# Late block-table and overlap arithmetic on the vector engine: pacing across the expert-phase ticks

A Trainium2 kernel in raw Bass, reviewed for correctness before it was run.

## The reference

~~~python
import numpy as np
import jax
import jax.numpy as jnp
def _softmax(x, axis=-1):
    return jax.nn.softmax(x, axis=axis)
def _gelu(x):
    return jax.nn.gelu(x, approximate=True)
def _silu(x):
    return jax.nn.silu(x)
def _sigmoid(x):
    return jax.nn.sigmoid(x)
def _layernorm(x, axis=-1, eps=1e-05):
    m = jnp.mean(x, axis=axis, keepdims=True)
    v = jnp.var(x, axis=axis, keepdims=True)
    return (x - m) / jnp.sqrt(v + eps)
def _scatter_add(tgt, idx, src, axis=0):
    return tgt.at[idx].add(src)
def _segment_sum(src, seg, n):
    return jax.ops.segment_sum(src, seg, n)
kernel_name = 'mk_xattn_ffn_d1_seqx_r4_d671fd'
def setup_inputs(seed: int=0):
    np.random.seed(seed)
    _w = jnp.asarray
    def _rec_inputs():
        import jax
        import jax.numpy as jnp
        _rk = jax.random.key(seed)
        x = -0.000125 + 0.9999 * jax.random.normal(jax.random.fold_in(_rk, 1), (64, 128, 512), jnp.float32)
        _lenS = 128 - jax.random.randint(jax.random.fold_in(_rk, 7), (64,), 0, max(1, 128 // 4) + 1, jnp.int32)
        _lenS2 = 128 - jax.random.randint(jax.random.fold_in(_rk, 8), (64,), 0, max(1, 128 // 4) + 1, jnp.int32)
        _ctx_2048P = jax.random.normal(jax.random.fold_in(_rk, 11), (64, 16, 512), jnp.float32)
        _ctx_2048c = jax.random.dirichlet(jax.random.fold_in(_rk, 511), 0.3 * jnp.ones((16,), jnp.float32), (64, 128))
        _ctx_2048t = jnp.einsum('bsk,bkd->bsd', _ctx_2048c, _ctx_2048P)
        _ctx_2048t = _ctx_2048t * jax.lax.rsqrt(jnp.mean(jnp.square(_ctx_2048t)) + 1e-12) * 0.953939
        ctx_2048 = -0.000514642 + 1.00011 * (_ctx_2048t + 0.3 * jax.random.normal(jax.random.fold_in(_rk, 611), (64, 128, 512), jnp.float32))
        _validS = jnp.arange(128)[None, :] < _lenS[:, None]
        _validS2 = jnp.arange(128)[None, :] < _lenS2[:, None]
        _causal = jnp.tril(jnp.ones((128, 128), dtype=bool))
        mask_BxS2_bk0 = jnp.logical_not(jnp.broadcast_to(_validS2[:, :], (64, 128)))
        return (x, ctx_2048, mask_BxS2_bk0)
    x, ctx_2048, mask_BxS2_bk0 = _rec_inputs()
    def _L0_xattn_setup():
        import jax, jax.numpy as jnp
        import numpy as np
        key = jax.random.key(seed)
        k1, k2, k3 = jax.random.split(key, 3)
        B, S, D, M = (8, 512, 512, 128)
        hidden_states = jax.random.normal(k1, (B, S, D), dtype=jnp.float32)
        memory_tokens = jax.random.normal(k2, (B, M, D), dtype=jnp.float32)
        memory_mask = jax.random.randint(k3, (B, M), 0, 2).astype(jnp.bool_)
        return {'hidden_states': hidden_states, 'memory_tokens': memory_tokens, 'memory_mask': memory_mask}
    _L0_xattn_all = _L0_xattn_setup()
    _L0_xattn_in = {k: v for k, v in _L0_xattn_all.items() if k in ()}
    del _L0_xattn_all
    def _L0_ffn_setup():
        import jax, jax.numpy as jnp
        import numpy as np
        B, S, H = (4, 512, 512)
        E = 8
        F = H // E
        TOPK = 2
        LORA_R = 16
        LORA_SCALE = 1.0
        key = jax.random.key(seed)
        ks = jax.random.split(key, 7)
        x = jax.random.normal(ks[0], (B, S, H), dtype=jnp.float32)
        G = jax.random.normal(ks[1], (H, E), dtype=jnp.float32)
        gate_w = jax.random.normal(ks[2], (E, F, H), dtype=jnp.float32) * np.float32(np.sqrt(2.0 / H))
        up_w = jax.random.normal(ks[3], (E, F, H), dtype=jnp.float32) * np.float32(np.sqrt(2.0 / H))
        down_w = jax.random.normal(ks[4], (E, H, F), dtype=jnp.float32) * np.float32(np.sqrt(2.0 / F))
        lora_A = jax.random.normal(ks[5], (E, LORA_R, H), dtype=jnp.float32) * np.float32(np.sqrt(2.0 / H))
        lora_B = jax.random.normal(ks[6], (E, H, LORA_R), dtype=jnp.float32) * np.float32(np.sqrt(2.0 / LORA_R))
        return {'x': x, 'G': G, 'gate_w': gate_w, 'up_w': up_w, 'down_w': down_w, 'lora_A': lora_A, 'lora_B': lora_B}
    _L0_ffn_all = _L0_ffn_setup()
    _L0_ffn_in = {k: v for k, v in _L0_ffn_all.items() if k in ('G', 'gate_w', 'up_w', 'down_w', 'lora_A', 'lora_B')}
    del _L0_ffn_all
    return {'x': x, 'ctx_2048': ctx_2048, 'mask_BxS2_bk0': mask_BxS2_bk0, 'L0_ffn_G': _L0_ffn_in['G'], 'L0_ffn_gate_w': _L0_ffn_in['gate_w'], 'L0_ffn_up_w': _L0_ffn_in['up_w'], 'L0_ffn_down_w': _L0_ffn_in['down_w'], 'L0_ffn_lora_A': _L0_ffn_in['lora_A'], 'L0_ffn_lora_B': _L0_ffn_in['lora_B']}
def reference(x, ctx_2048, mask_BxS2_bk0, L0_ffn_G, L0_ffn_gate_w, L0_ffn_up_w, L0_ffn_down_w, L0_ffn_lora_A, L0_ffn_lora_B):
    import jax
    import jax.numpy as jnp
    def _L0_xattn_ref(hidden_states, memory_tokens, memory_mask):
        import jax, jax.numpy as jnp
        import numpy as np
        B, S, D = hidden_states.shape
        scale = 1.0 / jnp.sqrt(jnp.asarray(D, hidden_states.dtype))
        scores = jnp.einsum('bsd,bmd->bsm', hidden_states, memory_tokens) * scale
        neg_inf = jnp.asarray(-1e+30, scores.dtype)
        scores = jnp.where(memory_mask[:, None, :], scores, neg_inf)
        attn = jax.nn.softmax(scores, axis=-1)
        readout = jnp.einsum('bsm,bmd->bsd', attn, memory_tokens)
        valid_b = jnp.any(memory_mask, axis=-1)
        out = jnp.where(valid_b[:, None, None], readout, jnp.zeros_like(readout))
        return out
    def _L0_ffn_ref(x, G, gate_w, up_w, down_w, lora_A, lora_B):
        import jax, jax.numpy as jnp
        import numpy as np
        B, S, H = (4, 512, 512)
        E = 8
        F = H // E
        TOPK = 2
        LORA_R = 16
        LORA_SCALE = 1.0
        scores = jax.nn.softmax(jnp.einsum('bsh,he->bse', x, G), axis=-1)
        value, indices = jax.lax.top_k(scores, TOPK)
        onehot = jax.nn.one_hot(indices, E, dtype=value.dtype)
        w = jnp.einsum('bsk,bske->bse', value, onehot)
        gate = jax.nn.silu(jnp.einsum('bsh,efh->bsef', x, gate_w))
        up = jnp.einsum('bsh,efh->bsef', x, up_w)
        gated = gate * up
        out = jnp.einsum('bsef,bse,ehf->bsh', gated, w, down_w)
        lr = jnp.einsum('bsh,erh->bser', x, lora_A)
        out = out + LORA_SCALE * jnp.einsum('bser,bse,ehr->bsh', lr, w, lora_B)
        return out
    x = x + _L0_xattn_ref(_layernorm(x, axis=-1), ctx_2048, mask_BxS2_bk0)
    x = x + _L0_ffn_ref(_layernorm(x, axis=-1), L0_ffn_G, L0_ffn_gate_w, L0_ffn_up_w, L0_ffn_down_w, L0_ffn_lora_A, L0_ffn_lora_B)
    return x
_drawn_inputs = setup_inputs
def setup_inputs(seed=0):
    import zlib
    import numpy as np
    out = dict(_drawn_inputs(seed))
    spreads = {}
    factors = {}
    for name, (base, spread) in spreads.items():
        noise = np.random.default_rng([zlib.crc32(name.encode()), seed]).standard_normal(out[name].shape)
        drawn = base * np.exp(spread * noise) if base else spread * noise
        out[name] = jnp.asarray(drawn.astype(out[name].dtype))
    for name, factor in factors.items():
        out[name] = (out[name] * factor).astype(out[name].dtype)
    return out
~~~

## The kernel before

This version passed the check below.

Parts that the change does not touch are left out, as marked.

~~~python
from contextlib import ExitStack
import numpy as np
import concourse.bass as bass
from concourse import mybir
F32 = mybir.dt.float32
F32R = mybir.dt.float32r
BF16 = mybir.dt.bfloat16
I32 = mybir.dt.int32
U32 = mybir.dt.uint32
U8 = mybir.dt.uint8
ALU = mybir.AluOpType
ACT = mybir.ActivationFunctionType
AX = mybir.AxisListType
B, S, D = 64, 128, 512
P = 128
KD = D // P
E, FE, R = 8, 64, 16
TOK = B * S
EPS = 1e-5
BIG = 1e30
SCALE = 1.0 / np.sqrt(float(D))
TB = 4
NB = B // TB
EP = E - 1
REGION = TOK + 2 * P
PADS = [REGION * e + P for e in range(EP)]
FIRST = [at + P for at in PADS]
NOWHERE = EP * REGION
ROWS = NOWHERE + P
XW, SHIFT, RSTD, W1, ROW1, W2, ROW2, TOKEN = 520, 512, 513, 514, 515, 516, 517, 518
ZW = D + XW
NQ = TOK // P + EP - 1
GU = 2 * FE + R
WE = KD * GU
Q = FE // 2
KG = 3 * Q
assert 2 * R == Q
BA = 11
KA = TB * BA - (EP - 1)
COVER = TB * BA + 2 * EP
KEPT = 64
GB, EB = 4, 3
assert E <= 1 << EB
GROUPS = [range(at, min(at + GB, hi)) for lo, hi in ((0, KA), (KA, NQ)) for at in range(lo, hi, GB)]
EARLY_GROUPS = -(-KA // GB)
assert COVER <= NQ
GP = 32
SEG = 3 * E
SWEEP = B + 2
WARM = 44, 12
TICKS = 2 * NQ + 3
TALLY, EARLY_TABLE = TB * BA + 4, TB * BA + 10
RANKED, SHARED, PACE, TABLE, SKIP = 1, 5, 3, 27, 34
RX, RC, RE = 11, 6, 16
assert RC % 2 == 0
CG, CT = D, D + E
CW = CT + KD * (S + E)
RO, RS = 9, 12
RI = RO + RS
IDENT, BEFORE, BASE, ROW0, LAST0, IOTA, NEXT, PART, SIGN, LOW, IDS, STRIPS, PACK = np.cumsum(
    [0, P, P, 2 * E, 2 * E, 2 * E, E, SEG, 1, 1, 1, TB, 2 * E]).tolist()
NCONST = PACK + len(GROUPS)
def xattn_moe(nc, x, cc, mask, wg, dn, g, consts, out):
    with ExitStack() as stack:
        def sb_of(held, name, shape, dt=F32):
            return held.enter_context(nc.sbuf_tensor(name, [P] + shape, dt))
        def sb(name, shape, dt=F32):
            return sb_of(stack, name, shape, dt)
        def sem(name):
            return stack.enter_context(nc.semaphore(name))
        def bank(name):
            return stack.enter_context(nc.psum_tensor(name, [P, 512], F32))
        bank0, bank1, bank2, bank3 = (bank(f"bank{i}") for i in range(4))
        rd_ps = [stack.enter_context(nc.psum_tensor(f"rd{i}", [P, 1024], F32)) for i in range(2)]
        RD, RG = 256, 768
        xT_ps, sc_ps, pT_ps, rt_ps = bank0, bank1, bank2, bank3
        GMEAN, TABLES, OVER, PROD, STRIP = 128, (64, 256), 448, 0, 256
# ... lines 78 to 83 left out
        g_strip, g_parts = sb("g_strip", [KD, GP]), sb("g_parts", [S])
        const_sb = sb("const_sb", [NCONST])
        ident = const_sb[:, IDENT:IDENT + P]
        before, after, ones, tile_of = sb("before", [P], BF16), sb("after", [P], BF16), sb("ones", [P], BF16), sb("tile_of", [B], BF16)
        base = sb("base", [2 * E], BF16)
# ... lines 89 to 95 left out
        Z = 16
        counts, filled, n_blocks = sb("counts", [2, E], I32), sb("filled", [2, E], I32), sb("n_blocks", [2, E], I32)
        left_i, total127, filled128 = sb("left_i", [2, E], I32), sb("total127", [2, E]), sb("filled128", [2, E])
        n_left, scan = sb("n_left", [2, E]), [sb(f"scan{i}", [2, Z + SEG]) for i in range(2)]
        starts, past, picked = sb("starts", [2, SEG + 1]), sb("past", [2, SEG]), sb("picked", [2, SEG])
        row_at, jump, jumps = sb("row_at", [2, SEG + 1]), sb("jump", [2, SEG]), sb("jumps", [2])
        bounds, over = sb("bounds", [2, SEG + 1]), sb("over", [2])
        lanes, skip = sb("lanes", [2, COVER - KA], BF16), sb("skip", [2, COVER - KA], I32)
        expert, table, first_row = sb("expert", [2]), sb("table", [4]), sb("first_row", [2, NQ], I32)
        packed = sb("packed", [2, len(GROUPS)], I32)
        with ExitStack() as sweep:
# ... lines 107 to 129 left out
        x1_rows = nc.dram_tensor("x1_rows", (ROWS, XW), F32).ap()
        z_rows = nc.dram_tensor("z_rows", (ROWS, ZW), F32).ap()
# ... lines 132 to 152 left out
        x1_scattered = [sem(f"x1_scattered{i}") for i in range(RE // TB)]
        total_done, tab_set, tab_step, table_ready, tabT_done, tabT_ready = map(
            sem, ("total_done", "tab_set", "tab_step", "table_ready", "tabT_done", "tabT_ready"))
        lanes_done, skip_ready = sem("lanes_done"), sem("skip_ready")
        padded = [sem(f"padded{k}") for k in range(2)]
# ... lines 158 to 169 left out
        def early_group(n):
            return next(i for i, (lo, hi) in enumerate(early) if n < hi)
        def read_ahead(t):
            return {0: [], 1: [4, 5], 2: [6, 7], 3: [8, 9]}.get(t, [t + 6] if t + 6 < B else [])
        def in_sweep(t, stage):
            return 0 <= t - stage < B
        def blocks_of(i):
            return ((0, KA), (KA, NQ))[i]
        def groups_of(i):
            return ((0, EARLY_GROUPS), (EARLY_GROUPS, len(GROUPS)))[i]
# ... lines 180 to 259 left out
        def _(pe):
# ... lines 261 to 295 left out
            def context_by_g(i):
                pe.wait_ge(strips_ready, i + 1)
                if i >= 1:
                    pe.wait_ge(x1_ready, 2 * i - 1)
                pe.matmul(rd_ps[0][:, PROD:PROD + 2 * E], g_parts[:], const_sb[:, STRIPS:STRIPS + 2 * E], start=True, stop=True).then_inc(prod_done, 1)
            def mean_g():
                pe.wait_ge(avg_set, 1)
# ... lines 303 to 306 left out
            def turn_prob(n):
# ... lines 308 to 310 left out
                if n % 2 == 0:
                    pe.wait_ge(strips_ready, n // 2 + 1)
                pe.transpose(pT_ps[:, 0:S], prob[:, n % 2, :], ident).then_inc(pT_done, 1)
            def readout(n):
                pe.wait_ge(pT_ready, n + 1)
# ... lines 316 to 346 left out
            def total(m):
                add_rest(m - 1).then_inc(total_done, 1)
            def turn_table(i):
                (lo, hi), (first, last) = blocks_of(i), groups_of(i)
                pe.wait_ge(table_ready, 2 * i + 2)
                for k in range(4):
                    what = const_sb[:, PACK + first:PACK + last] if k < 2 else ident[:, lo:hi]
# ... lines 354 to 362 left out
            pe.wait_ge(any_ready, 1)
            pe.matmul(rt_ps[:, 0:B], any_sb[0:B, :].broadcast_to([B, P]), ident[0:B, 0:B], start=True, stop=True).then_inc(valid_done, 1)
            warm_up(WARM[1])
            for t in range(SWEEP):
# ... lines 367 to 415 left out
            def turn_gated(q):
                pe.wait_ge(gg_ready, q + 1)
                if q >= 1:
                    pe.wait_ge(lo_ready, q)
                pe.transpose(gT_ps[0:KG, 0:P], gg[:, q % 2, :], ident).then_inc(ggT_done, 1)
            def down(q, at):
                j = q % 2
# ... lines 423 to 431 left out
            for t in range(TICKS):
# ... lines 433 to 455 left out
                if t == SKIP:
                    pe.wait_ge(tab_step, 49)
                    pe.wait_ge(tabT_ready, 2)
                    pe.matmul(rt_ps[:, OVER:OVER + 2 * (COVER - KA)], ones[:], lanes[:].rearrange("p k q -> p (k q)"), start=False, stop=True, skip_group_check=True).then_inc(lanes_done, 1)
        @block.scalar
        def _(act):
# ... lines 462 to 496 left out
            def down_hi(i):
                act.wait_ge(dn_loaded, 16 * (i + 1))
                if i >= 2:
                    act.wait_ge(dn_ready, i - 1)
                act.activation(dn_hi[:, i % 2, :].bitcast(F32R), dn_part(i).bitcast(F32), ACT.Copy, scale=const_sb[:, SIGN:SIGN + 1]).then_inc(dn_hi_ready, 1)
            def down_left(i):
                act.wait_ge(dn_hi_ready, i + 1)
                act.activation(dn_part(i).bitcast(F32), dn_part(i).bitcast(F32), ACT.Copy, scale=const_sb[:, LOW:LOW + 1]).then_inc(dn_low_left, 1)
            def softmax_exp(n):
                act.wait_ge(masked_ready, n + 1)
# ... lines 507 to 515 left out
            act.dma_start(mask_sb[0:B, :], mask).then_inc(mask_loaded, 16)
            act.dma_start(const_sb[:], consts).then_inc(const_loaded, 16)
            act.dma_start(g_sb[:], g).then_inc(g_loaded, 16)
            act.wait_ge(const_loaded, 16)
            act.copy(tile_of[:], ident[:, 0:B]).then_inc(before_ready, 1)
            act.copy(before[:], const_sb[:, BEFORE:BEFORE + P]).then_inc(before_ready, 1)
            act.copy(base[:], const_sb[:, BASE:BASE + 2 * E]).then_inc(before_ready, 1)
            normalise_x(0)
            act.wait_ge(valid_done, 1)
# ... lines 525 to 581 left out
        def _(dve):
# ... lines 583 to 595 left out
            def x_var(m):
# ... lines 597 to 600 left out
                else:
                    dve.wait_ge(early_step, 5 * len(early))
                dve.tensor_scalar(var[:, 0, :], mv[:, m % 2, 0, :, 1], EPS, None, ALU.add).then_inc(x_var_ready, 1)
            def x_norm(m):
                dve.wait_ge(x_scale_ready, m - 1)
# ... lines 606 to 610 left out
            def mask_rows():
                dve.wait_ge(mask_loaded, 16)
                dve.tensor_reduce(any_sb[0:B, :], mask_sb[0:B, :], AX.X, ALU.max).then_inc(any_ready, 1)
                dve.memset(bias[:], 0.0).then_inc(bias_ready, 1)
                dve.wait_ge(any_ready, 1)
                dve.wait_ge(bias_ready, 1)
                dve.tensor_scalar(bias[0:B, 0:S], mask_sb[0:B, :], any_sb[0:B, :], BIG, ALU.subtract, ALU.mult).then_inc(bias_ready, 1)
            def mask_scores(n):
                dve.wait_ge(scores_done, n + 1)
                if n >= 2:
                    dve.wait_ge(prob_ready, n - 1)
                dve.tensor_tensor_reduce(masked[:, n % 2, :], sc_ps[:, 0:S], zeros[:], -SCALE, 3e38, ALU.add, ALU.min,
                                         rowmin[:, n % 2, :]).then_inc(masked_ready, 1)
            def row_weights(n):
# ... lines 625 to 628 left out
            def add_readout(n):
# ... lines 630 to 635 left out
                dve.scalar_tensor_tensor(out=xe[:, n % RE, 0:D], in0=rd_ps[n % 2][:, RD:RG], scalar=rinv[:, n % 2, :], in1=x_sb[:, n % RX, :],
                                         op0=ALU.mult, op1=ALU.add).then_inc(x1_ready, 1)
            def stats_x1(n):
                dve.wait_ge(x1_ready, n + 1)
# ... lines 640 to 648 left out
            def add_logits(n):
# ... lines 650 to 655 left out
                dve.scalar_tensor_tensor(out=lg[:, m % 2, b, :], in0=rd_ps[n % 2][:, RG:RG + E], scalar=rinv[:, n % 2, :], in1=xg[:, n % 2, :],
                                         op0=ALU.mult, op1=ALU.add).then_inc(logit_ready, 1)
            def slots_of(m):
                at = TB * m % RE
                return slice(at, at + TB)
            def best(n):
                m, b = divmod(n, TB)
                dve.wait_ge(logit_ready, n + 1)
                if m >= 2 and b == 0:
                    dve.wait_ge(gap_step, 2 * (m - 1))
                dve.max(top[:, m % 2, b, :], lg[:, m % 2, b, :]).then_inc(top_ready, 1)
            def which_best(n):
                m, b = divmod(n, TB)
# ... lines 669 to 672 left out
            def choose_pair(m):
                first, second = which[:, m % 2, :, 0], which[:, m % 2, :, 1]
                dve.wait_ge(which_ready, TB * m + TB)
                if m >= 1:
                    dve.wait_ge(turn_step, 2 * m)
                    dve.wait_ge(hot_ready, m)
                dve.tensor_tensor(pair[:, :, 0], first, second, ALU.min)
                dve.tensor_tensor(pair[:, :, 1], first, second, ALU.max)
                dve.tensor_tensor(turned[:], first, second, ALU.is_gt).then_inc(pair_ready, 1)
            def choose_hot(m):
# ... lines 683 to 685 left out
                dve.tensor_tensor(hot[:, m % 2, :, :].rearrange("p b (k e) -> p b k e", k=2),
                                  pair[:].rearrange("p b (k o) -> p b k o", o=1).broadcast_to([P, TB, 2, E]),
                                  const_sb[:, IOTA:IOTA + E].rearrange("p (b k e) -> p b k e", b=1, k=1).broadcast_to([P, TB, 2, E]),
                                  ALU.is_equal).then_inc(hot_ready, 1)
            def locate_place(m):
# ... lines 691 to 697 left out
            def locate_row(m):
                dve.wait_ge(place_ready, m + 1)
                with nc.allow_low_precision(reason="one row number and zeros, exact in float32"):
                    dve.tensor_reduce(xe[:, slots_of(m), ROW1:ROW2 + 1:2].bitcast(I32), place[:], AX.X, ALU.add).then_inc(row_ready, 1)
            def weigh_sum(m):
                dve.wait_ge(lexp_ready, m + 1)
                dve.tensor_reduce(lsum[:], lexp[:, :, 0:E], AX.X, ALU.add).then_inc(lsum_ready, 1)
            def weigh_inverse(m):
                dve.wait_ge(lsum_ready, m + 1)
                dve.reciprocal(linv[:], lsum[:]).then_inc(linv_ready, 1)
            def weigh_row(m):
                own = slots_of(m)
                dve.wait_ge(linv_ready, m + 1)
                dve.scalar_tensor_tensor(out=xe[:, own, W1:W2 + 1:2], in0=lexp[:, :, E:E + 2], scalar=0.5,
                                         in1=linv[:].rearrange("p (b o) -> p b o", o=1).broadcast_to([P, TB, 2]),
                                         op0=ALU.mult, op1=ALU.mult).then_inc(weight_ready, 1)
            def number(m):
                dve.tensor_scalar(xe[:, slots_of(m), TOKEN].bitcast(I32), const_sb[:, IDS:IDS + TB], float(TB * P * m), None, ALU.add).then_inc(token_ready, 1)
            def centre_g():
                dve.wait_ge(mean_done, 1)
                dve.tensor_copy(g_mean[:], pT_ps[:, GMEAN:GMEAN + E]).then_inc(mean_ready, 1)
                dve.wait_ge(mean_ready, 1)
                dve.tensor_tensor(g_strip[:, :, 0:E], g_sb[:], g_mean[:].rearrange("p (k e) -> p k e", k=1).broadcast_to([P, KD, E]), ALU.subtract).then_inc(g_centred, 1)
            EARLY, LATE = 4, 26
            q_here = const_sb[:, PART:PART + 1]
            def per_pass(at, n):
                return const_sb[:, at:at + 2 * n].rearrange("p (k e) -> p k e", k=2)
            def tally():
                return rt_ps[:, 0:2 * E].rearrange("p (k e) -> p k e", k=2)
            def filled_blocks():
                dve.wait_ge(tab_set, 5)
                dve.wait_ge(total_done, 1)
                dve.tensor_tensor(counts[:], tally(), per_pass(ROW0, E), ALU.subtract).then_inc(tab_step, 1)
                dve.wait_ge(tab_step, 1)
                dve.tensor_scalar(filled[:], counts[:], 7, None, ALU.logical_shift_right).then_inc(tab_step, 1)
                dve.wait_ge(tab_step, 2)
                dve.tensor_scalar(scan[0][:, :, Z:Z + E], filled[:], 1.0, None, ALU.mult).then_inc(tab_step, 1)
                dve.tensor_scalar(filled128[:], filled[:], -float(P), None, ALU.mult).then_inc(tab_step, 1)
            def late_counts():
                dve.wait_ge(total_done, 2)
                dve.tensor_tensor(total127[:], tally(), per_pass(LAST0, E), ALU.subtract).then_inc(tab_step, 1)
                dve.wait_ge(tab_step, 17)
                dve.tensor_tensor(left_i[:], total127[:], filled128[:], ALU.add).then_inc(tab_step, 1)
                dve.wait_ge(tab_step, 18)
                dve.tensor_scalar(n_blocks[:], left_i[:], 7, None, ALU.logical_shift_right).then_inc(tab_step, 1)
                dve.wait_ge(tab_step, 19)
                dve.tensor_scalar(n_left[:], n_blocks[:], 1.0, None, ALU.mult).then_inc(tab_step, 1)
            def late_blocks():
                two, others = (scan[0][:, :, Z + i * E:Z + (i + 1) * E] for i in (1, 2))
                dve.tensor_scalar(scan[0][:, :, Z:Z + E], filled[:], 1.0, None, ALU.mult).then_inc(tab_step, 1)
                dve.wait_ge(tab_step, 20)
                dve.tensor_scalar(two, n_left[:], 2.0, None, ALU.min).then_inc(tab_step, 1)
                dve.scalar_tensor_tensor(out=starts[:, :, E:2 * E], in0=n_left[:], scalar=-float(P), in1=total127[:], op0=ALU.mult, op1=ALU.add).then_inc(tab_step, 1)
                dve.wait_ge(tab_step, 23)
                dve.tensor_tensor(others, n_left[:], two, ALU.subtract).then_inc(tab_step, 1)
                dve.tensor_tensor(starts[:, :, E:2 * E], starts[:, :, E:2 * E], per_pass(LAST0, E), ALU.add).then_inc(tab_step, 1)
                dve.wait_ge(tab_step, 25)
                dve.scalar_tensor_tensor(out=starts[:, :, 2 * E:SEG], in0=two, scalar=float(P), in1=starts[:, :, E:2 * E], op0=ALU.mult, op1=ALU.add).then_inc(tab_step, 1)
            def sum_up(done, shifts, n):
                for i, step in enumerate(shifts):
                    have, to = scan[i % 2], scan[1 - i % 2]
                    dve.wait_ge(tab_step, done + i)
                    dve.tensor_tensor(to[:, :, Z:Z + n], have[:, :, Z:Z + n], have[:, :, Z - step:Z - step + n], ALU.add).then_inc(tab_step, 1)
            def place_blocks(done, n):
                dve.wait_ge(tab_step, done)
                dve.tensor_scalar(past[:, :, 0:n], scan[1][:, :, Z:Z + n], q_here, None, ALU.is_le).then_inc(tab_step, 1)
                dve.tensor_scalar(row_at[:, :, 0:n + 1], scan[1][:, :, Z - 1:Z + n], q_here, -float(P), ALU.subtract, ALU.mult).then_inc(tab_step, 1)
                dve.wait_ge(tab_step, done + 2)
                dve.tensor_tensor(row_at[:, :, 0:n + 1], row_at[:, :, 0:n + 1], starts[:, :, 0:n + 1], ALU.add).then_inc(tab_step, 1)
            def jump_blocks(done, n):
                dve.wait_ge(tab_step, done)
                dve.tensor_tensor(jump[:, :, 0:n], row_at[:, :, 1:n + 1], row_at[:, :, 0:n], ALU.subtract).then_inc(tab_step, 1)
                dve.tensor_tensor(picked[:, :, 0:n], past[:, :, 0:n],
                                  const_sb[:, NEXT:NEXT + n].rearrange("p (k e) -> p k e", k=1).broadcast_to([P, 2, n]), ALU.mult).then_inc(tab_step, 1)
                dve.wait_ge(tab_step, done + 2)
                dve.tensor_tensor(jump[:, :, 0:n], jump[:, :, 0:n], past[:, :, 0:n], ALU.mult).then_inc(tab_step, 1)
                dve.tensor_reduce(expert[:], picked[:, :, 0:n], AX.X, ALU.add).then_inc(tab_step, 1)
                dve.wait_ge(tab_step, done + 4)
                dve.tensor_reduce(jumps[:], jump[:, :, 0:n], AX.X, ALU.add).then_inc(tab_step, 1)
            def set_table(done):
                dve.wait_ge(tab_step, done)
                dve.tensor_tensor(jumps[:], jumps[:], row_at[:, :, 0], ALU.add).then_inc(tab_step, 1)
                dve.tensor_scalar(table[:, 0:2], expert[:], 1.0, None, ALU.mult).then_inc(table_ready, 1)
                dve.wait_ge(tab_step, done + 1)
                dve.tensor_scalar(table[:, 2:4], jumps[:], float(NOWHERE), None, ALU.min).then_inc(table_ready, 1)
            def overlap():
                for i in (1, 2):
                    dve.tensor_tensor(bounds[:, :, i * E:i * E + E], per_pass(ROW0, E), filled128[:], ALU.subtract).then_inc(tab_step, 1)
                dve.wait_ge(tab_step, 42)
                dve.tensor_tensor(jump[:], bounds[:, :, 1:], bounds[:, :, 0:SEG], ALU.subtract).then_inc(tab_step, 1)
                dve.wait_ge(tab_step, 43)
                dve.tensor_tensor(jump[:], jump[:], past[:], ALU.mult).then_inc(tab_step, 1)
                dve.wait_ge(tab_step, 44)
                dve.tensor_reduce(over[:], jump[:], AX.X, ALU.add).then_inc(tab_step, 1)
            def overlap_lanes():
                dve.wait_ge(tab_step, 45)
                dve.wait_ge(table_ready, 4)
                dve.tensor_tensor(over[:], over[:], table[:, 2:4], ALU.subtract).then_inc(tab_step, 1)
                dve.wait_ge(tab_step, 46)
                dve.tensor_scalar(over[:], over[:], 0.0, float(P), ALU.max, ALU.min).then_inc(tab_step, 1)
                dve.wait_ge(tab_step, 47)
                for k in range(2):
                    dve.tensor_scalar(lanes[:, k, :], ident[:, KA:COVER], over[:, k:k + 1], None, ALU.mult).then_inc(tab_step, 1)
            def keep_skip():
                dve.wait_ge(lanes_done, 1)
                dve.tensor_scalar(skip[:].rearrange("p k q -> p (k q)"), rt_ps[:, OVER:OVER + 2 * (COVER - KA)], q_here, float(ROWS),
                                  ALU.is_gt, ALU.mult).then_inc(skip_ready, 1)
            def keep_table(i):
                (lo, hi), (first, last) = blocks_of(i), groups_of(i)
                at = TABLES[i] + 2 * (last - first)
                dve.wait_ge(tabT_done, i + 1)
                dve.tensor_copy(packed[KEPT:KEPT + 1, :, first:last], rt_ps[KEPT:KEPT + 1, TABLES[i]:at].rearrange("p (k g) -> p k g", k=2))
                dve.tensor_copy(first_row[KEPT:KEPT + 1, :, lo:hi],
                                rt_ps[KEPT:KEPT + 1, at:at + 2 * (hi - lo)].rearrange("p (k q) -> p k q", k=2)).then_inc(tabT_ready, 1)
            dve.memset(zeros[:], 0.0)
            dve.memset(g_strip[:, :, E:GP], 0.0).then_inc(g_centred, 1)
            dve.memset(scan[0][:], 0.0).then_inc(tab_set, 1)
            dve.memset(scan[1][:], 0.0).then_inc(tab_set, 1)
            dve.memset(starts[:], float(NOWHERE)).then_inc(tab_set, 1)
            dve.memset(bounds[:], 0.0).then_inc(tab_set, 1)
            stats_x(0)
            mean_x(0)
            stats_x(1)
            mean_x(1)
            mask_rows()
            for n in (2, 3):
                stats_x(n)
                mean_x(n)
            for t in range(SWEEP):
# ... lines 827 to 853 left out
                    add_logits(t - 2)
                for n in ahead[0:1]:
                    mean_x(n)
                for n in ahead[1:]:
                    stats_x(n)
                    mean_x(n)
                if t == 1:
                    dve.wait_ge(tab_set, 4)
                    dve.wait_ge(const_loaded, 16)
                    dve.tensor_copy(starts[:, :, 0:E], per_pass(ROW0, E)).then_inc(tab_set, 1)
                if in_sweep(t, 2):
                    best(t - 2)
                    add_readout(t - 2)
                if t % TB == 1 and t // TB + 1 in range(2, NB):
                    x_var(t // TB + 1)
                if t % TB == 2 and t // TB + 1 in range(2, NB):
                    x_norm(t // TB + 1)
                if in_sweep(t, 2):
                    which_best(t - 2)
                if in_sweep(t, 8) and (t - 8) % TB == 0:
                    weigh_sum((t - 8) // TB)
                if t == TALLY + 1:
                    filled_blocks()
                if t == TALLY + 2:
                    sum_up(EARLY, (1, 2, 4), E)
                if t == TALLY + 3:
                    place_blocks(EARLY + 3, E)
                if t == TALLY + 4:
                    jump_blocks(EARLY + 6, E)
                if t == TALLY + 5:
                    set_table(EARLY + 11)
                if t == EARLY_TABLE:
                    keep_table(0)
            stats_x1(B - 1)
            mean_x1(B - 1)
            choose_pair(NB - 1)
            choose_hot(NB - 1)
            def twice(rows):
                return bass.AP(tensor=rows.tensor, offset=rows.offset, ap=[list(rows.ap[0]), [Q, 2], [1, Q + R]])
            def halves(rows):
                return rows.rearrange("p (i c) -> p i c", c=Q)
            def gated(q):
                j = q % 2
                dve.wait_ge(th_ready, q + 1)
                if q >= 2:
                    dve.wait_ge(gg_ready, q - 1)
                dve.scalar_tensor_tensor(out=halves(t1[:, j, :])[:, 0:3:2, :], in0=halves(th[:, j, :]), scalar=1.0, in1=halves(gu_ps[j][:, 0:FE]),
                                         op0=ALU.add, op1=ALU.mult).then_inc(t1_ready, 1)
                dve.wait_ge(t1_ready, q + 1)
                if q >= 2:
                    dve.wait_ge(ggT_done, q - 1)
                dve.tensor_tensor(gg[:, j, :].rearrange("p (i c) -> p i c", i=2), t1[:, j, :].rearrange("p (i c) -> p i c", i=2),
                                  twice(gu_ps[j][:, FE:GU]), ALU.mult).then_inc(gg_ready, 1)
            def gated_lo(q):
                dve.wait_ge(hi_ready, q + 1)
                if q >= 2:
                    dve.wait_ge(y_done, q - 1)
                dve.tensor_tensor(ggT_b[0:KG, q % 2, :], gT_ps[0:KG, 0:P], ggT_a[0:KG, q % 2, :].bitcast(F32), ALU.subtract).then_inc(lo_ready, 1)
            def gated_again(q):
                dve.tensor_copy(ggT_a[KG:P, q % 2, :], ggT_a[0:Q, q % 2, :].bitcast(F32))
                dve.tensor_copy(ggT_b[KG:P, q % 2, :], ggT_a[2 * Q:KG, q % 2, :].bitcast(F32)).then_inc(again, 1)
            def add_expert(q):
                (k, at), row = divmod(q, NQ), rows_of(q)
                weight, to = D + (W1, W2)[k], D + (ROW2, TOKEN)[k]
                dve.wait_ge(y_done, q + 1)
                if KA <= at < COVER:
                    dve.wait_ge(skip_ready, 1)
                    place_at = row[:, to:to + 1].bitcast(I32)
                    dve.tensor_tensor(place_at, place_at, skip[:, k, at - KA:at - KA + 1], ALU.add)
                dve.scalar_tensor_tensor(out=row[:, D:2 * D], in0=y_ps[q % 2][:], scalar=row[:, weight:weight + 1], in1=row[:, D:2 * D],
                                         op0=ALU.mult, op1=ALU.add).then_inc(z_ready, 1)
            dve.memset(t1[:, :, Q:2 * Q], 2.0)
            for t in range(TICKS):
                into, part, back = (in_tick(t, i) for i in (1, 2, 3))
                if into is not None:
                    gated(into)
                if part is not None:
                    gated_lo(part)
                    gated_again(part)
                if back is not None:
                    add_expert(back)
                if t == RANKED + 1:
                    locate_place(NB - 1)
                    locate_row(NB - 1)
                if t == SHARED:
                    weigh_sum(NB - 1)
                    number(NB - 1)
                    weigh_inverse(NB - 1)
                    weigh_row(NB - 1)
                if t == SHARED + PACE:
                    late_counts()
                if t == SHARED + 2 * PACE:
                    late_blocks()
                if t == SHARED + 3 * PACE:
                    sum_up(LATE, (1, 2, 4, 8, 16), SEG)
                if t == SHARED + 4 * PACE:
                    place_blocks(LATE + 5, SEG)
                if t == SHARED + 5 * PACE:
                    jump_blocks(LATE + 8, SEG)
                if t == SHARED + 6 * PACE:
                    set_table(LATE + 13)
                if t == TABLE:
                    keep_table(1)
                if t == SKIP - 2 * PACE:
                    overlap()
                if t == SKIP - PACE:
                    overlap_lanes()
                if t == SKIP:
                    keep_skip()
        @block.gpsimd
        def _(pool):
            def early_norms(i):
                lo, hi = early[i]
                m, b, done = lo // TB, slice(lo % TB, lo % TB + hi - lo), 5 * i
                pool.wait_ge(mv1_ready, hi)
                if i >= 1:
                    pool.wait_ge(early_step, done)
                pool.tensor_scalar(var[:, 0, b], mv[:, m, 0, b, 1], EPS, None, ALU.add).then_inc(early_step, 1)
                pool.tensor_scalar(neg[:, 0, b], mv[:, m, 0, b, 0], -1.0, None, ALU.mult).then_inc(early_step, 1)
                pool.wait_ge(early_step, done + 2)
                pool.tensor_tensor(norm[:, m, 0, b, 1], var[:, 0, b], nhalf[:, 0, b], ALU.pow).then_inc(early_step, 1)
                pool.wait_ge(early_step, done + 3)
                pool.tensor_tensor(norm[:, m, 0, b, 0], neg[:, 0, b], norm[:, m, 0, b, 1], ALU.mult).then_inc(early_step, 1)
                pool.tensor_tensor(std1[:, m, b], var[:, 0, b], norm[:, m, 0, b, 1], ALU.mult).then_inc(early_step, 1)
            def x_scale(m):
                pool.wait_ge(x_var_ready, m - 1)
                pool.wait_ge(xn_ready, TB * (m - 1))
                pool.tensor_tensor(norm[:, m % 2, 0, :, 1], var[:, 0, :], nhalf[:, 0, :], ALU.pow).then_inc(x_scale_ready, 1)
            def norms(m):
                own = slice(TB * m % RE, TB * m % RE + TB)
                pool.wait_ge(mv2_ready, TB * m + TB)
                if m >= 1:
                    pool.wait_ge(norm_step, 4 * m)
                pool.tensor_scalar(var[:, 1, :], mv[:, m % 2, 1, :, 1], EPS, None, ALU.add).then_inc(norm_step, 1)
                pool.tensor_scalar(neg[:, 1, :], mv[:, m % 2, 1, :, 0], -1.0, None, ALU.mult).then_inc(norm_step, 1)
                pool.wait_ge(norm_step, 4 * m + 2)
# ... lines 990 to 992 left out
            def gaps(m):
# ... lines 994 to 996 left out
                if m >= 1:
                    pool.wait_ge(weight_ready, m)
                pool.tensor_tensor(lexp[:, :, 0:E], mine, mine[:, :, 0:1].broadcast_to([P, TB, E]), ALU.subtract).then_inc(gap_step, 1)
                pool.wait_ge(gap_step, 2 * m + 1)
                pool.tensor_tensor(lexp[:, :, 0:E], lexp[:, :, 0:E], xe[:, own, RSTD:RSTD + 1].broadcast_to([P, TB, E]), ALU.mult).then_inc(gap_step, 1)
            def rows_at(row, at):
                return bass.IndirectOffsetOnAxis(ap=row[:, at:at + 1].bitcast(I32), axis=0)
            def turn_gaps(m):
# ... lines 1005 to 1007 left out
                pool.wait_ge(turn_step, 2 * m + 1)
                pool.tensor_tensor(lexp[:, :, E + 1], lexp[:, :, 1], lexp[:, :, E], ALU.subtract).then_inc(turn_step, 1)
            def scatter_x1(n):
                m, row = n // TB, xe[:, n % RE, :]
# ... lines 1012 to 1017 left out
            def down_parts(i):
                pool.wait_ge(dn_low_left, i + 1)
                pool.tensor_tensor(dn_part(i), dn_part(i).bitcast(F32), dn_hi[:, i % 2, :], ALU.add).then_inc(dn_ready, 1)
            def scatter_block(q):
                row = rows_of(q)
# ... lines 1023 to 1038 left out
            pool.wait_ge(const_loaded, 16)
            pool.tensor_scalar(after[:], const_sb[:, BEFORE:BEFORE + P], -1.0, 1.0, ALU.mult, ALU.add).then_inc(after_set, 1)
            pool.tensor_scalar(pad[:, D + ROW2:D + TOKEN + 1].bitcast(I32), const_sb[:, PART:PART + 1].broadcast_to([P, 2]), float(ROWS), None, ALU.add).then_inc(pad_set, 1)
            for t in range(SWEEP):
                if t % TB == 2 and t // TB + 1 in range(2, NB):
                    x_scale(t // TB + 1)
                if in_sweep(t, 10):
                    pool.wait_ge(x1_ready, min(t - 2, B))
                    scatter_x1(t - 10)
                if in_sweep(t, 6) and (t - 6) % TB == 0:
# ... lines 1049 to 1063 left out
def kernel(x, ctx_2048, mask_BxS2_bk0, L0_ffn_G, L0_ffn_gate_w, L0_ffn_up_w, L0_ffn_down_w, L0_ffn_lora_A, L0_ffn_lora_B):
# ... lines 1065 to 1069 left out
    by_feature = ctx.transpose(0, 2, 1).reshape(B, KD, P, S).transpose(0, 2, 1, 3)
    by_feature = np.concatenate([by_feature, np.broadcast_to(g, (B, P, KD, E))], 3).reshape(B, P, KD * (S + E))
    cc = np.concatenate([ctx, np.zeros((B, P, E), np.float32), by_feature], 2)
    gate, up, down, lora_a, lora_b = (np.asarray(w) for w in (L0_ffn_gate_w, L0_ffn_up_w, L0_ffn_down_w, L0_ffn_lora_A, L0_ffn_lora_B))
# ... lines 1074 to 1081 left out
    consts[0, BASE:BASE + 2 * E] = first
    consts[:, ROW0:ROW0 + 2 * E] = first
    consts[:, LAST0:LAST0 + 2 * E] = first - (P - 1)
    consts[:, IOTA:IOTA + E] = np.arange(E)
    consts[:, NEXT:NEXT + SEG] = np.tile(np.append(np.ones(E - 1), 1 - E), 3)
    consts[:, NEXT + SEG - 1] = 0
    consts[:, PART] = np.arange(P)
    consts[Q + R:2 * Q, LOW] = consts[KG:, LOW] = 1
    consts[:, SIGN] = 1 - 2 * consts[:, LOW]
    for i, group in enumerate(GROUPS):
        consts[list(group), PACK + i] = 2.0 ** (EB * np.arange(len(group)))
    consts[:, IDS:IDS + TB] = np.arange(P)[:, None] + P * np.arange(TB)
# ... lines 1094 to 1099 left out
    args = [nc.dram_tensor(n, a.shape, mybir.dt.from_np(a.dtype), kind="ExternalInput").ap() for n, a in arrays.items()]
    args.append(nc.dram_tensor("out_x", (TOK, D), F32, kind="ExternalOutput").ap())
# ... lines 1102 to 1104 left out
~~~

## The change

The second block table and the overlap lanes are built on the vector engine while the expert phase runs. The earlier version issued each stage as one burst every third tick, and each burst held back the next tick's gating and accumulation work. This version cuts every stage at its own semaphore waits into small parts and issues one part per tick through `step = t - SHARED - 1`, so that each dependent instruction's latency hides behind ordinary expert work. The early table in the sweep still runs whole stages, as loops over the same parts.

~~~diff
--- before.py
+++ after.py
@@ -49,9 +49,9 @@
 SWEEP = B + 2
 WARM = 44, 12
 TICKS = 2 * NQ + 3
 TALLY, EARLY_TABLE = TB * BA + 4, TB * BA + 10
-RANKED, SHARED, PACE, TABLE, SKIP = 1, 5, 3, 27, 34
+RANKED, SHARED, TABLE, SKIP = 1, 5, 27, 34
 RX, RC, RE = 11, 6, 16
 assert RC % 2 == 0
 CG, CT = D, D + E
 CW = CT + KD * (S + E)
@@ -732,73 +732,93 @@
                 dve.tensor_scalar(filled[:], counts[:], 7, None, ALU.logical_shift_right).then_inc(tab_step, 1)
                 dve.wait_ge(tab_step, 2)
                 dve.tensor_scalar(scan[0][:, :, Z:Z + E], filled[:], 1.0, None, ALU.mult).then_inc(tab_step, 1)
                 dve.tensor_scalar(filled128[:], filled[:], -float(P), None, ALU.mult).then_inc(tab_step, 1)
-            def late_counts():
-                dve.wait_ge(total_done, 2)
-                dve.tensor_tensor(total127[:], tally(), per_pass(LAST0, E), ALU.subtract).then_inc(tab_step, 1)
-                dve.wait_ge(tab_step, 17)
-                dve.tensor_tensor(left_i[:], total127[:], filled128[:], ALU.add).then_inc(tab_step, 1)
-                dve.wait_ge(tab_step, 18)
-                dve.tensor_scalar(n_blocks[:], left_i[:], 7, None, ALU.logical_shift_right).then_inc(tab_step, 1)
-                dve.wait_ge(tab_step, 19)
-                dve.tensor_scalar(n_left[:], n_blocks[:], 1.0, None, ALU.mult).then_inc(tab_step, 1)
-            def late_blocks():
+            def late_counts(part):
+                if part == 0:
+                    dve.wait_ge(total_done, 2)
+                    dve.tensor_tensor(total127[:], tally(), per_pass(LAST0, E), ALU.subtract).then_inc(tab_step, 1)
+                if part == 1:
+                    dve.wait_ge(tab_step, 17)
+                    dve.tensor_tensor(left_i[:], total127[:], filled128[:], ALU.add).then_inc(tab_step, 1)
+                if part == 2:
+                    dve.wait_ge(tab_step, 18)
+                    dve.tensor_scalar(n_blocks[:], left_i[:], 7, None, ALU.logical_shift_right).then_inc(tab_step, 1)
+                if part == 3:
+                    dve.wait_ge(tab_step, 19)
+                    dve.tensor_scalar(n_left[:], n_blocks[:], 1.0, None, ALU.mult).then_inc(tab_step, 1)
+            def late_blocks(part):
                 two, others = (scan[0][:, :, Z + i * E:Z + (i + 1) * E] for i in (1, 2))
-                dve.tensor_scalar(scan[0][:, :, Z:Z + E], filled[:], 1.0, None, ALU.mult).then_inc(tab_step, 1)
-                dve.wait_ge(tab_step, 20)
-                dve.tensor_scalar(two, n_left[:], 2.0, None, ALU.min).then_inc(tab_step, 1)
-                dve.scalar_tensor_tensor(out=starts[:, :, E:2 * E], in0=n_left[:], scalar=-float(P), in1=total127[:], op0=ALU.mult, op1=ALU.add).then_inc(tab_step, 1)
-                dve.wait_ge(tab_step, 23)
-                dve.tensor_tensor(others, n_left[:], two, ALU.subtract).then_inc(tab_step, 1)
-                dve.tensor_tensor(starts[:, :, E:2 * E], starts[:, :, E:2 * E], per_pass(LAST0, E), ALU.add).then_inc(tab_step, 1)
-                dve.wait_ge(tab_step, 25)
-                dve.scalar_tensor_tensor(out=starts[:, :, 2 * E:SEG], in0=two, scalar=float(P), in1=starts[:, :, E:2 * E], op0=ALU.mult, op1=ALU.add).then_inc(tab_step, 1)
-            def sum_up(done, shifts, n):
-                for i, step in enumerate(shifts):
-                    have, to = scan[i % 2], scan[1 - i % 2]
-                    dve.wait_ge(tab_step, done + i)
-                    dve.tensor_tensor(to[:, :, Z:Z + n], have[:, :, Z:Z + n], have[:, :, Z - step:Z - step + n], ALU.add).then_inc(tab_step, 1)
-            def place_blocks(done, n):
-                dve.wait_ge(tab_step, done)
-                dve.tensor_scalar(past[:, :, 0:n], scan[1][:, :, Z:Z + n], q_here, None, ALU.is_le).then_inc(tab_step, 1)
-                dve.tensor_scalar(row_at[:, :, 0:n + 1], scan[1][:, :, Z - 1:Z + n], q_here, -float(P), ALU.subtract, ALU.mult).then_inc(tab_step, 1)
-                dve.wait_ge(tab_step, done + 2)
-                dve.tensor_tensor(row_at[:, :, 0:n + 1], row_at[:, :, 0:n + 1], starts[:, :, 0:n + 1], ALU.add).then_inc(tab_step, 1)
-            def jump_blocks(done, n):
-                dve.wait_ge(tab_step, done)
-                dve.tensor_tensor(jump[:, :, 0:n], row_at[:, :, 1:n + 1], row_at[:, :, 0:n], ALU.subtract).then_inc(tab_step, 1)
-                dve.tensor_tensor(picked[:, :, 0:n], past[:, :, 0:n],
-                                  const_sb[:, NEXT:NEXT + n].rearrange("p (k e) -> p k e", k=1).broadcast_to([P, 2, n]), ALU.mult).then_inc(tab_step, 1)
-                dve.wait_ge(tab_step, done + 2)
-                dve.tensor_tensor(jump[:, :, 0:n], jump[:, :, 0:n], past[:, :, 0:n], ALU.mult).then_inc(tab_step, 1)
-                dve.tensor_reduce(expert[:], picked[:, :, 0:n], AX.X, ALU.add).then_inc(tab_step, 1)
-                dve.wait_ge(tab_step, done + 4)
-                dve.tensor_reduce(jumps[:], jump[:, :, 0:n], AX.X, ALU.add).then_inc(tab_step, 1)
-            def set_table(done):
-                dve.wait_ge(tab_step, done)
-                dve.tensor_tensor(jumps[:], jumps[:], row_at[:, :, 0], ALU.add).then_inc(tab_step, 1)
-                dve.tensor_scalar(table[:, 0:2], expert[:], 1.0, None, ALU.mult).then_inc(table_ready, 1)
-                dve.wait_ge(tab_step, done + 1)
-                dve.tensor_scalar(table[:, 2:4], jumps[:], float(NOWHERE), None, ALU.min).then_inc(table_ready, 1)
-            def overlap():
-                for i in (1, 2):
-                    dve.tensor_tensor(bounds[:, :, i * E:i * E + E], per_pass(ROW0, E), filled128[:], ALU.subtract).then_inc(tab_step, 1)
-                dve.wait_ge(tab_step, 42)
-                dve.tensor_tensor(jump[:], bounds[:, :, 1:], bounds[:, :, 0:SEG], ALU.subtract).then_inc(tab_step, 1)
-                dve.wait_ge(tab_step, 43)
-                dve.tensor_tensor(jump[:], jump[:], past[:], ALU.mult).then_inc(tab_step, 1)
-                dve.wait_ge(tab_step, 44)
-                dve.tensor_reduce(over[:], jump[:], AX.X, ALU.add).then_inc(tab_step, 1)
-            def overlap_lanes():
-                dve.wait_ge(tab_step, 45)
-                dve.wait_ge(table_ready, 4)
-                dve.tensor_tensor(over[:], over[:], table[:, 2:4], ALU.subtract).then_inc(tab_step, 1)
-                dve.wait_ge(tab_step, 46)
-                dve.tensor_scalar(over[:], over[:], 0.0, float(P), ALU.max, ALU.min).then_inc(tab_step, 1)
-                dve.wait_ge(tab_step, 47)
-                for k in range(2):
-                    dve.tensor_scalar(lanes[:, k, :], ident[:, KA:COVER], over[:, k:k + 1], None, ALU.mult).then_inc(tab_step, 1)
+                if part == 0:
+                    dve.tensor_scalar(scan[0][:, :, Z:Z + E], filled[:], 1.0, None, ALU.mult).then_inc(tab_step, 1)
+                    dve.wait_ge(tab_step, 20)
+                    dve.tensor_scalar(two, n_left[:], 2.0, None, ALU.min).then_inc(tab_step, 1)
+                    dve.scalar_tensor_tensor(out=starts[:, :, E:2 * E], in0=n_left[:], scalar=-float(P), in1=total127[:], op0=ALU.mult, op1=ALU.add).then_inc(tab_step, 1)
+                if part == 1:
+                    dve.wait_ge(tab_step, 23)
+                    dve.tensor_tensor(others, n_left[:], two, ALU.subtract).then_inc(tab_step, 1)
+                    dve.tensor_tensor(starts[:, :, E:2 * E], starts[:, :, E:2 * E], per_pass(LAST0, E), ALU.add).then_inc(tab_step, 1)
+                if part == 2:
+                    dve.wait_ge(tab_step, 25)
+                    dve.scalar_tensor_tensor(out=starts[:, :, 2 * E:SEG], in0=two, scalar=float(P), in1=starts[:, :, E:2 * E], op0=ALU.mult, op1=ALU.add).then_inc(tab_step, 1)
+            def sum_up(done, i, step, n):
+                have, to = scan[i % 2], scan[1 - i % 2]
+                dve.wait_ge(tab_step, done + i)
+                dve.tensor_tensor(to[:, :, Z:Z + n], have[:, :, Z:Z + n], have[:, :, Z - step:Z - step + n], ALU.add).then_inc(tab_step, 1)
+            def place_blocks(done, part, n):
+                if part == 0:
+                    dve.wait_ge(tab_step, done)
+                    dve.tensor_scalar(past[:, :, 0:n], scan[1][:, :, Z:Z + n], q_here, None, ALU.is_le).then_inc(tab_step, 1)
+                    dve.tensor_scalar(row_at[:, :, 0:n + 1], scan[1][:, :, Z - 1:Z + n], q_here, -float(P), ALU.subtract, ALU.mult).then_inc(tab_step, 1)
+                if part == 1:
+                    dve.wait_ge(tab_step, done + 2)
+                    dve.tensor_tensor(row_at[:, :, 0:n + 1], row_at[:, :, 0:n + 1], starts[:, :, 0:n + 1], ALU.add).then_inc(tab_step, 1)
+            def jump_blocks(done, part, n):
+                if part == 0:
+                    dve.wait_ge(tab_step, done)
+                    dve.tensor_tensor(jump[:, :, 0:n], row_at[:, :, 1:n + 1], row_at[:, :, 0:n], ALU.subtract).then_inc(tab_step, 1)
+                    dve.tensor_tensor(picked[:, :, 0:n], past[:, :, 0:n],
+                                      const_sb[:, NEXT:NEXT + n].rearrange("p (k e) -> p k e", k=1).broadcast_to([P, 2, n]), ALU.mult).then_inc(tab_step, 1)
+                if part == 1:
+                    dve.wait_ge(tab_step, done + 2)
+                    dve.tensor_tensor(jump[:, :, 0:n], jump[:, :, 0:n], past[:, :, 0:n], ALU.mult).then_inc(tab_step, 1)
+                    dve.tensor_reduce(expert[:], picked[:, :, 0:n], AX.X, ALU.add).then_inc(tab_step, 1)
+                if part == 2:
+                    dve.wait_ge(tab_step, done + 4)
+                    dve.tensor_reduce(jumps[:], jump[:, :, 0:n], AX.X, ALU.add).then_inc(tab_step, 1)
+            def set_table(done, part):
+                if part == 0:
+                    dve.wait_ge(tab_step, done)
+                    dve.tensor_tensor(jumps[:], jumps[:], row_at[:, :, 0], ALU.add).then_inc(tab_step, 1)
+                    dve.tensor_scalar(table[:, 0:2], expert[:], 1.0, None, ALU.mult).then_inc(table_ready, 1)
+                if part == 1:
+                    dve.wait_ge(tab_step, done + 1)
+                    dve.tensor_scalar(table[:, 2:4], jumps[:], float(NOWHERE), None, ALU.min).then_inc(table_ready, 1)
+            def overlap(part):
+                if part == 0:
+                    for i in (1, 2):
+                        dve.tensor_tensor(bounds[:, :, i * E:i * E + E], per_pass(ROW0, E), filled128[:], ALU.subtract).then_inc(tab_step, 1)
+                if part == 1:
+                    dve.wait_ge(tab_step, 42)
+                    dve.tensor_tensor(jump[:], bounds[:, :, 1:], bounds[:, :, 0:SEG], ALU.subtract).then_inc(tab_step, 1)
+                if part == 2:
+                    dve.wait_ge(tab_step, 43)
+                    dve.tensor_tensor(jump[:], jump[:], past[:], ALU.mult).then_inc(tab_step, 1)
+                if part == 3:
+                    dve.wait_ge(tab_step, 44)
+                    dve.tensor_reduce(over[:], jump[:], AX.X, ALU.add).then_inc(tab_step, 1)
+            def overlap_lanes(part):
+                if part == 0:
+                    dve.wait_ge(tab_step, 45)
+                    dve.wait_ge(table_ready, 4)
+                    dve.tensor_tensor(over[:], over[:], table[:, 2:4], ALU.subtract).then_inc(tab_step, 1)
+                if part == 1:
+                    dve.wait_ge(tab_step, 46)
+                    dve.tensor_scalar(over[:], over[:], 0.0, float(P), ALU.max, ALU.min).then_inc(tab_step, 1)
+                if part == 2:
+                    dve.wait_ge(tab_step, 47)
+                    for k in range(2):
+                        dve.tensor_scalar(lanes[:, k, :], ident[:, KA:COVER], over[:, k:k + 1], None, ALU.mult).then_inc(tab_step, 1)
             def keep_skip():
                 dve.wait_ge(lanes_done, 1)
                 dve.tensor_scalar(skip[:].rearrange("p k q -> p (k q)"), rt_ps[:, OVER:OVER + 2 * (COVER - KA)], q_here, float(ROWS),
                                   ALU.is_gt, ALU.mult).then_inc(skip_ready, 1)
@@ -874,15 +894,19 @@
                     weigh_sum((t - 8) // TB)
                 if t == TALLY + 1:
                     filled_blocks()
                 if t == TALLY + 2:
-                    sum_up(EARLY, (1, 2, 4), E)
+                    for i in range(3):
+                        sum_up(EARLY, i, 1 << i, E)
                 if t == TALLY + 3:
-                    place_blocks(EARLY + 3, E)
+                    for part in range(2):
+                        place_blocks(EARLY + 3, part, E)
                 if t == TALLY + 4:
-                    jump_blocks(EARLY + 6, E)
+                    for part in range(3):
+                        jump_blocks(EARLY + 6, part, E)
                 if t == TALLY + 5:
-                    set_table(EARLY + 11)
+                    for part in range(2):
+                        set_table(EARLY + 11, part)
                 if t == EARLY_TABLE:
                     keep_table(0)
             stats_x1(B - 1)
             mean_x1(B - 1)
@@ -939,26 +963,27 @@
                     weigh_sum(NB - 1)
                     number(NB - 1)
                     weigh_inverse(NB - 1)
                     weigh_row(NB - 1)
-                if t == SHARED + PACE:
-                    late_counts()
-                if t == SHARED + 2 * PACE:
-                    late_blocks()
-                if t == SHARED + 3 * PACE:
-                    sum_up(LATE, (1, 2, 4, 8, 16), SEG)
-                if t == SHARED + 4 * PACE:
-                    place_blocks(LATE + 5, SEG)
-                if t == SHARED + 5 * PACE:
-                    jump_blocks(LATE + 8, SEG)
-                if t == SHARED + 6 * PACE:
-                    set_table(LATE + 13)
+                step = t - SHARED - 1
+                if step in range(0, 4):
+                    late_counts(step)
+                if step in range(4, 7):
+                    late_blocks(step - 4)
+                if step in range(7, 12):
+                    sum_up(LATE, step - 7, 1 << step - 7, SEG)
+                if step in range(12, 14):
+                    place_blocks(LATE + 5, step - 12, SEG)
+                if step in range(14, 17):
+                    jump_blocks(LATE + 8, step - 14, SEG)
+                if step in range(17, 19):
+                    set_table(LATE + 13, step - 17)
                 if t == TABLE:
                     keep_table(1)
-                if t == SKIP - 2 * PACE:
-                    overlap()
-                if t == SKIP - PACE:
-                    overlap_lanes()
+                if step in range(19, 23):
+                    overlap(step - 19)
+                if step in range(23, 26):
+                    overlap_lanes(step - 23)
                 if t == SKIP:
                     keep_skip()
         @block.gpsimd
         def _(pool):
~~~

## The check

The check is the build for the chip, then a run in the instruction-level simulator with its race detector on. The run must end, and the outputs must be finite and agree with the reference within bounds. The ways it can end:

A. it passes
B. a data race: two accesses to the same memory (SBUF, PSUM or DRAM) that nothing orders, a PSUM bank conflict among them
C. a semaphore race: a wait that different increments can meet, or an increment or clear that is not ordered with a wait and can change what the wait sees
D. deadlock or hang: instructions wait on each other for ever, whether the build finds the cycle, the simulator stops, or the run times out
E. NaN or inf turns up in an output or on the way
F. wrong values: finite, but they differ from the reference by more than the check allows
G. a read of memory that was never written or still holds another tile's data, or an access out of bounds
H. the build refuses the kernel: no space, an operand or instruction that the hardware rules do not allow, or a check of the builder such as low-precision accumulation
I. the chip stops the program with an error

## The review, before the run

**Semaphore counts (highest risk).** All waits on `tab_step` are absolute, so any lost increment would break the chain.
- Early table: `filled_blocks` ends at 4, three `sum_up` at 7, `place_blocks` at 10, `jump_blocks` at 15, `set_table` at 16.
- `late_counts` parts give 17, 18, 19, 20.
- `late_blocks` gives 21 to 23, then 24 and 25, then 26, which equals `LATE`.
- Five `sum_up` calls reach 31, matching `LATE + 5`. `place_blocks` reaches 34, matching `LATE + 8`. `jump_blocks` reaches 39, matching `LATE + 13`. `set_table` reaches 40.
- `overlap` gives 41 and 42, then 43, 44, 45. `overlap_lanes` gives 46, 47, then 48 and 49.

The tensor engine's `pe.wait_ge(tab_step, 49)` matches. Every wait precedes the same instruction as before. The Trainium skill's VectorE page says queue order alone does not make a same-engine read-after-write safe. Each such dependence here keeps its explicit wait.

**Tick map.** `step` 0 is t = 6.
- Counts run at 6–9, blocks at 10–12, sums at 13–17, places at 18–19 and jumps at 20–22.
- `set_table` runs at 23–24, `overlap` at 25–28 and `overlap_lanes` at 29–31.
- The ranges are contiguous, cover 0 to 25 and fit in `TICKS` = 143. Each part is called exactly once.

**Shifts.** `1 << step - 7` parses as `1 << (step - 7)`, giving 1, 2, 4, 8, 16. Buffer parity follows i, so i = 4 writes `scan[1]`, which `place_blocks` reads. The early i = 2 also ends in `scan[1]`. The largest shift reads from column Z − 16 = 0, inside the zeroed padding.

**Changed order.** Among the table steps, only `keep_table(1)` moves relative to the chain. It stays at t = 27, now after `overlap` parts 0 and 1 and before part 2.
- It reads `rt_ps` and writes `packed` and `first_row`. `overlap` writes `bounds`, `jump` and `over`, so they share nothing.
- `jump` was last read by increment 39, and `set_table` has already waited for 40.
- `overlap_lanes` reads `table` but never writes it, so the tensor engine's transpose of `table` is safe.

**Buffers used again from the early table.** `expert` and `table` are rewritten after `keep_table(0)` waited for `tabT_done`, which follows the tensor engine's wait on `table_ready`. `row_at`, `past` and `starts` are ordered by `tab_step`.

**Deadlock.** `late_counts` now waits for `total_done` 2 at t = 6 instead of 8. The tensor engine's issue point is not shown. The last ranking belongs to `RANKED` = 1 and its rows are located at t = 2, so the total should be issued well before tick 6. Even at the end of tensor tick 6 it would work, because `gated`, `gated_lo` and `add_expert` come earlier in the vector tick. This place deserves the least trust.

The second `table_ready` pair completes at t = 24 instead of 23. `keep_table(1)` stays at 27, and the transpose that feeds it appears tied to `TABLE`. Lanes finish at t = 31, as before, ahead of `SKIP` = 34. The first consumer of `skip` is block 38, which reaches `add_expert` near t = 41.

**PSUM.** The tally is read two ticks earlier, after `total_done`. The next visible write to `rt_ps` is `turn_table(1)`, which waits for `table_ready` 4, a consequence of that read. Reading columns 0 to 15 of this bank at t = 8 was clean before, so no expert-phase output can live there.

**Python scope.** `part` in the tick loop is reassigned from `in_tick` each tick and is not overwritten there. The `for part` and `for i` loops sit in the sweep. `step` does not collide with `tab_step` or `early_step`. `PACE` is gone from every shown use; a remaining use in hidden lines would stop the build.

**Numerics.** Operands, dtypes and operation order are identical. No new uninitialised read appears: `bounds` and `starts` are fully set before `filled_blocks` passes `tab_set` 5.

Chances: A 92%, B 2%, C 1%, D 2%, E 0%, F 1%, G 0%, H 2%, I 0%.
Forecast: A.

## The result

The version passed the check. It also gave the right result on a Trainium2 chip.

## Which parts matter

Each of these was run through the same check:

- the change without its part at lines 53 to 53 (from `RANKED, SHARED, PACE, TABLE, SKIP = 1, 5, 3, 27, 34`) of the kernel before: passed the check

## Why

**The vector instruction chain is the same; only its spacing changed.** In the sweep, the loops over `range(3)` and `range(2)` emit the instructions that the undivided functions emitted, in the same order. In the expert phase, `step = t - SHARED - 1` runs from 0 at t = 6 to 25 at t = 31. The ranges 0–4, 4–7, 7–12, 12–14, 14–17, 17–19, 19–23 and 23–26 meet without gap or overlap, so each part is issued exactly once.

**Semaphore counts.** All waits on `tab_step` are absolute.
- The early table ends at 16.
- The late parts carry it to 20, 26 (`LATE`), 31 (`LATE + 5`), 34 (`LATE + 8`), 39 (`LATE + 13`) and 40.
- `overlap` reaches 45 and `overlap_lanes` reaches 49, the number in `pe.wait_ge(tab_step, 49)`.

Every cut falls at an existing wait, and the wait stays with the instruction behind it. A range such as `range(7, 11)` would have lost one sum. `place_blocks` would then wait for 31 with 30 reached, and the missing increments would come from the same engine, behind that wait (not run).

**The prefix sum.** `1 << step - 7` is `1 << (step - 7)`, so the shifts are 1, 2, 4, 8 and 16. `scan[i % 2]` alternates, and the fifth sum writes `scan[1]`, which `place_blocks` reads. Starting the index one too high would swap the two buffers, but the first wait, `done + i`, would then ask for 27 with 26 reached, so the vector queue would stop there (not run).

**The finish against its consumers.** The last lanes are issued at t = 31. `keep_skip` comes at t = 34 and waits for `lanes_done`, which the tensor engine raises after its wait for 49. Four ticks of further delay in the `overlap` and `overlap_lanes` parts would put the last lanes at t = 35. In the vector queue `keep_skip` would then stand ahead of them, waiting on a matmul that waits for the lanes, and neither could move (not run). `set_table` ends at t = 24, ahead of `keep_table(1)` at t = 27.

**The one change of order among the table steps.** Ordinary expert work now falls between the parts of every stage. `keep_table(1)` used to precede `overlap`; now it falls between its parts 1 and 2. It touches `rt_ps`, `packed` and `first_row`, while `overlap` touches `bounds`, `jump`, `past`, `filled128`, `over` and constants. Nothing is shared. The rewrite of `jump` follows the wait for 42, past its last late-table read at 39.

**The earlier read of the tally.** `late_counts` part 0 reads `rt_ps` at t = 6 instead of t = 8, behind `dve.wait_ge(total_done, 2)`. The next shown writer, `turn_table(1)`, waits for `table_ready` 4, which depends on that read. The tensor engine's placement of the second total is in lines left out. The passing run shows that the wait was met and that the race detector found no conflict.

**What the runs decide.** The full version passed and gave the right result on a chip, so no executed line still needs `PACE`. With the edit at that constant left out, the kernel also passed, so removing the name is only tidying.

**What they do not settle.** No timing is given, so whether the finer spacing is faster is open. Other values of `SHARED`, `TABLE` and `SKIP` were not run.

## On a chip

The kernel gave the right result on a Trainium2 chip, so this run leaves little open about correctness. The Trainium skill's VectorE page reports that a same-engine read-after-write with no semaphore can return stale data on silicon; the code keeps a wait before each such dependence in the divided stages. One right run does not cover every timing between engines, and nothing shown measures the speed.

## The review in hindsight

The forecast was right. Two steps decided it: the running total of `tab_step` from 16 to 49 against every absolute wait, and the tick map showing that steps 0 to 25 are covered once. The review also found the only reordering among the table steps, `keep_table(1)` among the `overlap` parts, and closed it by comparing the tensors on both sides.

One argument was weaker than it reads: "Reading columns 0 to 15 of this bank at t = 8 was clean before, so no expert-phase output can live there." A clean read at one tick does not prove that. The Trainium skill's PSUM page also describes collisions by bank and quadrant, so the columns are not the right unit. What shown code does give is the wait on `total_done` 2 before the read and the `table_ready` 4 wait in `turn_table(1)` after it. Other tensor-engine work on that bank was left to the run to settle.

The review was fair in giving least trust to `total_done` being reached by t = 6, since the issue point lies in lines left out.

## What to carry to other kernels

When a stage is cut into parts spread over loop trips, check that the dispatch ranges cover every part once and add up the increments against each absolute wait. Check that each wait stays with the instruction it protects. Then list which unrelated steps now fall between the parts and compare the tensors they touch. Last, check that the final part is still issued ahead of the point where its own engine waits for something derived from it.
